# A change to a kernel

A Trainium2 kernel in raw Bass. Each change is traced through the code before it is run; then its result is given, and at the end why.

## The inputs

From the reference program:

~~~python
kernel_name = 'mk_decoder_postln_d2_seqx_r8_49f7e9'
~~~

The reference program's inputs, by name, type and shape:

~~~text
x: float32 [8, 56, 256]
ctx_2048: float32 [8, 1500, 256]
mask_BxS2_ik0: int32 [8, 1500]
L0_attn_Wq: float32 [256, 2048]
L0_attn_bq: float32 [2048]
L0_attn_Wk: float32 [256, 2048]
L0_attn_bk: float32 [2048]
L0_attn_Wv: float32 [256, 2048]
L0_attn_bv: float32 [2048]
L0_attn_Wo: float32 [2048, 256]
L0_attn_bo: float32 [256]
L0_xattn_Wq: float32 [256, 256]
L0_xattn_bq: float32 [256]
L0_xattn_Wkv: float32 [256, 512]
L0_xattn_bkv: float32 [512]
L0_xattn_Wp: float32 [256, 256]
L0_xattn_bp: float32 [256]
L0_ffn_w1: float32 [256, 256]
L0_ffn_w3: float32 [256, 256]
L0_ffn_w2: float32 [256, 256]
L0_ffn_wr: float32 [8, 256]
L1_attn_Wq: float32 [256, 256]
L1_attn_bq: float32 [256]
L1_attn_Wk: float32 [256, 256]
L1_attn_bk: float32 [256]
L1_attn_Wv: float32 [256, 256]
L1_attn_bv: float32 [256]
L1_attn_Wo: float32 [256, 256]
L1_attn_bo: float32 [256]
L1_xattn_Wq: float32 [256, 256]
L1_xattn_bq: float32 [256]
L1_xattn_Wk: float32 [256, 256]
L1_xattn_bk: float32 [256]
L1_xattn_Wv: float32 [256, 256]
L1_xattn_bv: float32 [256]
L1_xattn_Wo: float32 [256, 256]
L1_xattn_bo: float32 [256]
L1_xattn_ln_gamma: float32 [256]
L1_xattn_ln_beta: float32 [256]
L1_xattn_residual_scale: float32 []
L1_ffn_gate_weight: float32 [8, 256]
L1_ffn_gate_up_weights: float32 [8, 352, 256]
L1_ffn_down_weights: float32 [8, 256, 176]
L1_ffn_shared_gate_up: float32 [704, 256]
L1_ffn_shared_down: float32 [256, 352]
~~~

## The kernel

This version passes the check below. Parts that the changes do not touch are left out, as marked.

~~~python
import functools
from contextlib import ExitStack
import numpy as np
import concourse.bass as bass
from concourse import mybir
from concourse.alu_op_type import AluOpType as ALU
F32 = mybir.dt.float32
BF16 = mybir.dt.bfloat16
F16 = mybir.dt.float16
I16 = mybir.dt.int16
I32 = mybir.dt.int32
U32 = mybir.dt.uint32
ACT = mybir.ActivationFunctionType
AX = mybir.AxisListType
B, T, D, S = 8, 56, 256, 1500
# ... lines 16 to 18 left out
C2 = D // 128
KEYS = B * S
KP = 125
KT = KEYS // KP
H = 16
HD = D // H
# ... lines 25 to 29 left out
UNIT = 2 * KP
V_STEP = 2
UNITS = KEYS // UNIT
PAIRS = H // 2
BLOCK = 500
BLOCKS = KEYS // BLOCK
# ... lines 36 to 46 left out
HALF = S // 2
HALF_TILES = HALF // KP
HALF_UNITS = HALF // UNIT
# ... lines 50 to 52 left out
class Core:
# ... lines 54 to 68 left out
    def sems(self, prefix, names):
        return {n: self.sem(f"{prefix}_{n}") for n in names.split()}
def linker(engine, sem, before=0):
    done = [before]
# ... lines 73 to 79 left out
def keep_busy(nc, k, bank, n):
    for _ in range(n):
        nc.tensor.matmul(bank, k.ident_h[:], bcast(k.ident_h[:].unsqueeze(1), [128, 4, 128]), start=True, stop=True)
# ... lines 83 to 86 left out
        last = nc.vector.bn_stats(k.stats[:, t, :], k.sum[:, t, :])
    link(last)
    for t in range(TT):
        last = nc.vector.bn_aggr(k.mv[:, t, :], k.stats[:, t, :])
# ... lines 91 to 94 left out
        last = nc.vector.tensor_scalar(k.x_tok[:, t, :], k.sum[:, t, :], k.mv[:, t, 0:1],
                                       k.rstd[:, t:t + 1], ALU.subtract, ALU.mult)
# ... lines 97 to 108 left out
def norm_tensor(nc, pe, k, s, xT_psum, spare=None, fill=20):
    if spare is not None:
        keep_busy(nc, k, spare, fill)
    pe.wait_ge(s["x_ready"], 1)
# ... lines 113 to 119 stand in the diff
            if g >= 2:
                pe.wait_ge(s["shifted"], g - 1)
            for j, h in enumerate(heads):
                q, kk = score_operands(p, h)
                last = nc.tensor.matmul(sc[g % 2][0:TP, j * TP:(j + 1) * TP], q, kk,
                                        start=True, stop=True)
            last.then_inc(s["s_ready"], 1)
        if 2 <= g <= GROUPS + 1:
            i = g - 2
            pe.wait_ge(s["p_ready"], i + 1)
            if i >= 2:
                pe.wait_ge(s["pT_sbuf"], i - 1)
            for j in range(4):
                last = nc.tensor.transpose(pt[i % 2][0:TP, j * TP:(j + 1) * TP],
                                           k.prob[:, i % 2, j, :], k.ident[0:TP, 0:TP])
            last.then_inc(s["pT_ready"], 1)
        if g >= 3:
            i = g - 3
            pe.wait_ge(s["pT_sbuf"], i + 1)
            if i >= 2:
                pe.wait_ge(s["o_sbuf"], i - 1)
            for j in range(4):
# ... lines 142 to 150 stand in the diff
        ins.then_inc(s["t_link"], 1)
        dve.wait_ge(s["t_link"], n[0])
    for g in range(GROUPS + 1):
        if g < GROUPS:
            dve.wait_ge(s["s_ready"], g + 1)
            if g >= 2:
                dve.wait_ge(s["exp_done"], g - 1)
            n[0] += 1
            add_term(g, k.shift[:, g % 2, :, :], sc[g % 2]).then_inc(s["t_link"], 1)
            dve.wait_ge(s["t_link"], n[0])
            nc.vector.tensor_reduce(k.row[:, g % 2, 0:4], k.shift[:, g % 2], AX.X, ALU.max, negate=True)\
                .then_inc(s["shifted"], 1)
        if g >= 1:
            i = g - 1
            dve.wait_ge(s["exp_done"], i + 1)
            link(nc.vector.reciprocal(k.row[:, i % 2, 8:12], k.row[:, i % 2, 4:8]))
            if i >= 2:
                dve.wait_ge(s["pT_ready"], i - 1)
# ... lines 169 to 174 stand in the diff
            act.wait_ge(s["shifted"], g + 1)
            if g >= 2:
                act.wait_ge(s["p_ready"], g - 1)
# ... lines 178 to 197 left out
def layer0_attention(nc, k, d):
    k.phase = "a0"
    with ExitStack() as ctx:
        sb = lambda n, sh, dt=F32: ctx.enter_context(nc.sbuf_tensor(n, sh, dt))
# ... lines 202 to 209 left out
        mask = sb("a0_mask", [TP, TP])
# ... lines 211 to 215 left out
        ps = ctx.enter_context(nc.psum_tensor("a0_ps", [128, 8, 512], F32))
# ... lines 217 to 219 left out
        sc, pt, o = [ps[:, i, :] for i in (0, 1)], [ps[:, i, :] for i in (2, 3)], [ps[:, i, :] for i in (4, 5)]
        with nc.Block() as block:
# ... lines 222 to 271 left out
            def _(pe):
# ... lines 273 to 298 left out
                def score_operands(p, h):
# ... lines 300 to 303 left out
                def value_product(out, p, h, j, probs):
# ... lines 305 to 334 left out
            def _(dve):
# ... lines 336 to 339 left out
                for h in range(H):
                    dve.wait_ge(s["qk_ready"], 2 * h + 2)
                    nc.vector.tensor_scalar(k_T[:, h, :], ps[:, 2 * (h % 2) + 1, 0:TOKENS],
                                            bqk[:, 1, h:h + 1], None, ALU.add).then_inc(s["k_evac"], 1)
                for i in range(TT * 4):
                    t, n = i // 4, i % 4
                    dve.wait_ge(s["v_ready"], i + 1)
                    nc.vector.tensor_tensor(v[:, t, n * 512:(n + 1) * 512], ps[0:TP, 4 + i % 2, :],
                                            bv[:, n * 512:(n + 1) * 512], ALU.add).then_inc(s["v_evac"], 1)
                dve.wait_ge(s["mask"], 1)
                def add_term(g, out, scores):
# ... lines 351 to 356 left out
def load_keys(sp, k, pair, chunk):
    at = slice(chunk * CHUNK, (chunk + 1) * CHUNK)
    for side in range(2):
        h = 2 * pair + side
        for j, part in enumerate(K_PARTS):
            if part is not None:
                row = 64 * side + 16 * j
# ... lines 364 to 375 stand in the diff
FILLS = "pair", "low", "high"
# ... lines 377 to 387 stand in the diff
    return min(n, SHARED_FROM) + max(0, n - SHARED_FROM + 1) // 2
def folded_pair(T):
    pair, at = divmod(second(T) - BLOCKS - 2, BLOCKS)
    return pair if at == 0 and 0 <= pair < PAIRS - 1 else None
def steps(T):
    scoring, again = T < PAIRS * BLOCKS, 0 <= second(T) < PAIRS * BLOCKS
    sides = side_halves(T)
    for what, i in FIRST_ORDER if T < FIRST_PASS else ORDER:
        if what in FILLS and scoring or what in ("score", "total", "value") and again:
            yield what, i
        if (what, i) == ("pair", 0) and T % BLOCKS == 1 and 0 < T // BLOCKS <= PAIRS:
            yield "maxima", T // BLOCKS - 1
        if T < FIRST_PASS:
# ... lines 401 to 408 stand in the diff
    at, n = {}, 0
    for T in range(TIMES):
        for what, i in steps(T):
            if what == "pair":
                at[what, T, i] = n
                n += 2
            elif what == "low":
                at["one", T, 1], at["mixed", T, 0] = n, n + 1
                n += 2
# ... lines 418 to 424 stand in the diff
    return at
def taken_counts(place):
    kind = {n: what[0] for what, n in place.items()}
    kind.update({n + 1: "pair" for what, n in place.items() if what[0] == "pair"})
    counts, done = [], {"taken": 0, "placed": 0}
    for n in range(place["fold", PAIRS - 1] + 1):
        by = "placed" if kind[n] in ("maxima", "fold") else "taken"
        done[by] += 1
        counts.append((by, done[by]))
    return counts
def ring_banks(place):
    wide = min(n for what, n in place.items() if what[0] in ("pair", "one", "mixed") and what[1] >= FIRST_PASS)
    banks, before, last = [], [], {}
# ... lines 438 to 440 left out
        last[banks[n]] = n
    return banks, before
def layer0_cross_attention(nc, k, d):
    with ExitStack() as ctx:
        sb = lambda n, sh, dt=F32: ctx.enter_context(nc.sbuf_tensor(n, sh, dt))
# ... lines 446 to 476 left out
        q_heads = lambda x: x.rearrange("p t (h e) -> p (t h) e", e=HD)
# ... lines 478 to 487 left out
        fold = sb("c0_fold", [128, 2 * (HD + 1)])
        late = lambda np_, at, n: values[0:np_, KT * D // 2 + at:KT * D // 2 + at + n]
# ... lines 490 to 496 left out
        ctx_T = late(128, 0, 896).rearrange("p (c n) -> p c n", c=C2)
# ... lines 498 to 501 left out
        side_w = k.shared_w[:].rearrange("p (i c n) -> p i c n", i=2, c=C2)
        side_bk = sb("c0_sidebk", [128, C2])
        side_bv = k.shared_rows
        side_k = k_back_all[:, 0:K_SLOTS * C2 * UNIT].rearrange("p (s c n) -> p s c n", s=K_SLOTS, c=C2)
        side_v = halves_all[0:KP, 0:V_SLOTS * H * (HD + 1)]\
            .rearrange("p (s h e) -> p s h e", s=V_SLOTS, e=HD + 1)
        ps = ctx.enter_context(nc.psum_tensor("c0_ps", [128, 8, 512], F32))
        cs = k.sems("b0", "ones ones_row l0 l1 l2 kv k_max v_unit v_seen v_read k_scale k_inv k_int k_float k_back hi lo kT "
                   "placed stored vlink vzero v_reduced v_scale v_inv v_times v_int v_steps "
                   "q_load q q_link q_halves q_turned q_out q_stored")
# ... lines 512 to 515 left out
        ctx_src = d["ctx_T"].rearrange("(c p) n -> p c n", p=128)
# ... lines 517 to 520 left out
        side_loaded = s["side_l0"], s["side_l1"], s["side_l2"]
        k_stored = s["k_st0"], s["k_st1"], s["k_st2"]
        v_stored = s["v_st0"], s["v_st1"], s["v_st2"], s["v_st3"], s["v_st4"]
        y = ps[0:TP, 2:4, :].rearrange("p b (t n) -> p (b t) n", n=D)
        pv = ps[:, 3, 0:TOKENS]
        place = ring_places()
        taken = taken_counts(place)
        ring_bank, ring_before = ring_banks(place)
        ring = lambda n: ps[:, ring_bank[n], :]
        wide = HD + 1
        def rounds(engine, step, flush=lambda r: None, after={}):
# ... lines 532 to 540 left out
        def behind(work, r, u, lag):
            if u >= lag:
                work(r, u - lag)
            elif not (isinstance(r, int) and r == 0):
                work(r - 1, u - lag + IN_LOOP)
        def wait_unit(engine, sem, r, u, lag=0, per_unit=1):
            if isinstance(r, int) and r * IN_LOOP + u < lag:
                return
            engine.wait_ge(sem, per_unit * (r * IN_LOOP + (u - lag + 1)))
        with nc.Block() as block:
            @block.sync
# ... lines 552 to 560 stand in the diff
                def max_rows_of_ones(slot, third):
                    blocks = BLOCKS // 3
                    at = slice(third * blocks * BLOCK, (third + 1) * blocks * BLOCK)
                    for side in range(2):
                        row = 64 * side + MAX_ROW
# ... lines 566 to 571 left out
                def store(r, u):
                    if u % 2 == 0:
                        return
                    wait_unit(sp, cs["placed"], r, u)
# ... lines 576 to 602 left out
                def flush(r):
# ... lines 604 to 606 left out
                    for i in range(2):
                        sp.dma_start(side_w[:, i], d["c1_W"][1 + i].rearrange("(c p) n -> p c n", p=128))\
                            .then_inc(s["side_w"], 16)
                    sp.dma_start(side_bk[:], d["c1_bqk"][:, 1, :]).then_inc(s["side_w"], 16)
                    sp.dma_start(side_bv[:], d["c1_bv"].partition_broadcast(KP)).then_inc(s["side_w"], 16)
                    for m in range(ROW_SLOTS):
                        load_unit(m)
                    sp.wait_ge(cs["stored"], 2 * (UNITS // CHUNKS // 2) * 32)
# ... lines 615 to 620 left out
                def load_in_first_pass(T):
                    for c in (2, 3):
                        if T == 2 * c - 1:
                            sp.wait_ge(cs["stored"], (c + 1) * (UNITS // CHUNKS // 2) * 32)
# ... lines 625 to 631 left out
                for T in range(TIMES):
                    load_in_first_pass(T)
                    for part in side_halves(T):
# ... lines 635 to 650 stand in the diff
                                         side_v[:, j % V_SLOTS].rearrange("p h e -> p (h e)"))\
                                .then_inc(v_stored[j % V_SLOTS], 16)
                    if T == 2 * BLOCKS:
                        load_projection()
                    if 0 <= second(T) < PAIRS * BLOCKS:
                        pair, at = divmod(second(T), BLOCKS)
                        if at % (BLOCKS // CHUNKS) == BLOCKS // CHUNKS - 1 and pair + 2 < PAIRS:
# ... lines 658 to 666 stand in the diff
                nc.gpsimd.memset(fold[:], 0.0).then_inc(s["const"], 1)
                def scale_back(r, u):
                    wait_unit(pool, cs["k_float"], r, u)
                    nc.gpsimd.tensor_tensor(
                        k_back[:, u % 3].rearrange("p j (h e) -> p j h e", e=HD),
                        k_back[:, u % 3].rearrange("p j (h e) -> p j h e", e=HD),
                        bcast(k_scale[:, u % 3, :].rearrange("p (j h) -> p j h", j=2).unsqueeze(3),
                              [KP, 2, H, HD]), ALU.mult).then_inc(cs["k_back"], 1)
                def low(r, u):
# ... lines 676 to 685 left out
                for i in range(4):
                    pool.wait_ge(s["const"], i + 1)
                    of = slice((i % 2) * wide, (i % 2 + 1) * wide)
                    nc.gpsimd.affine_select(out=fold[:, of], in_=fold[:, of], compare_op=ALU.not_equal, fill=1.0,
                                            base=-32 * i, pattern=[[-1, wide]], channel_multiplier=1)\
                        .then_inc(s["const"], 1)
# ... lines 692 to 722 left out
            def _(pe):
                keep_busy(nc, k, ps[:, 7, :], 15)
                pe.wait_ge(cs["ones"], 1)
                def project(r, u):
# ... lines 727 to 729 left out
                    for kv in range(2):
                        of = slice(kv * D, (kv + 1) * D)
                        bank = ps[0:KP, 2 * (u % 3) + kv, :]
# ... lines 733 to 735 left out
                        for j in range(2):
                            for c in range(C2):
                                last = nc.tensor.matmul(bank[:, j * D:(j + 1) * D],
                                                        rows[:, u % 3, c, j * KP:(j + 1) * KP],
                                                        kv_w[:, c, of], start=False, stop=(c == C2 - 1),
                                                        skip_group_check=True)
# ... lines 742 to 775 left out
                def ring_free(n):
                    if ring_before[n] is not None:
                        by, count = taken[ring_before[n]]
                        pe.wait_ge(s[by], count)
# ... lines 780 to 804 left out
                def low_mixed(T):
# ... lines 806 to 810 left out
                    half_mixed(T, 0).then_inc(s["low"], 1)
                    first(T, 1, 1, n)
                def high_mixed(T):
                    n = place["one", T, 0]
                    ring_free(n)
                    pe.wait_ge(s["low"], T + 1)
                    half_mixed(T, 1).then_inc(s["given"], 1)
                    first(T, 1, 0, n)
                def maxima(pair):
# ... lines 820 to 827 left out
                    nc.tensor.matmul(ring(n)[MAX_ROW:MAX_ROW + 3, 384:448], row_parts[:, pair % 2, :, 3],
                                     k.ident_h[:, 0:64], start=True, stop=True)
                    nc.tensor.matmul(ring(n)[64 + MAX_ROW:64 + MAX_ROW + 3, 0:64], row_parts[:, pair % 2, :, 3],
                                     k.ident_h[:, 64:128], start=True, stop=True).then_inc(s["given"], 1)
                def side(part):
                    m, kind, half = part // 4, part // 2 % 2, part % 2
                    a = m % ROW_SLOTS
                    if part == 0:
# ... lines 836 to 851 stand in the diff
                                                    side_w[:, 0, c, half * 128:(half + 1) * 128],
                                                    rows[:, a, c, :], start=(c == 0), stop=(c == C2 - 1))
                        else:
                            last = nc.tensor.matmul(bank[0:KP, 0:D],
                                                    rows[:, a, c, half * KP:(half + 1) * KP],
                                                    side_w[:, 1, c, :], start=(c == 0), stop=(c == C2 - 1))
                    last.then_inc(done, 1)
                def score(n):
                    pair, tile = divmod(n, KT)
                    if tile == 0:
                        pe.wait_ge(s["placed"], taken[place["maxima", pair]][1])
# ... lines 863 to 870 left out
                def total_product(b):
# ... lines 872 to 875 left out
                    for g in range(4):
                        n = 2 * b + g // 2
                        last = nc.tensor.matmul(ps[32 * g:32 * g + 32, 3, 0:TOKENS], total[:],
                                                expo[:, n % SLOTS, g % 2, :], start=(at == 0), stop=False,
                                                skip_group_check=True)
                    last.then_inc(s["totals"], 1)
                def value_product(b):
# ... lines 883 to 886 left out
                    for g in range(4):
                        n, h = 2 * b + g // 2, 2 * pair + g % 2
                        last = nc.tensor.matmul(ps[32 * g:32 * g + HD, 3, 0:TOKENS],
                                                v_steps[:, n % KT, h * HD:(h + 1) * HD],
                                                probs[:, n % SLOTS, g % 2, :], start=False, stop=True,
                                                skip_group_check=True)
# ... lines 893 to 961 left out
            def _(dve):
# ... lines 963 to 1059 left out
                def first_values():
                    dve.wait_ge(cs["kT"], UNITS)
                    nc.vector.memset(side_v, 1.0).then_inc(s["side_ones"], 1)
                    dve.wait_ge(s["side_ones"], 3)
                    dve.wait_ge(s["side_w"], 64)
                    dve.wait_ge(cs["lo"], UNITS)
                def value_scale():
                    dve.wait_ge(cs["v_reduced"], 1)
                    nc.vector.tensor_scalar(k.v_scale[0:KP, :], v_reduced, 1.0 / 127.0, 1e-8, ALU.mult, ALU.max)\
                        .then_inc(cs["v_scale"], 1)
                    dve.wait_ge(cs["v_scale"], 1)
# ... lines 1071 to 1101 stand in the diff
                    if T == VALUES_AT:
                        value_scale()
                    for what, i in steps(T):
                        if what == "pair":
                            highest(place["pair", T, i], pair, i, at)
                            highest(place["pair", T, i] + 1, pair, 4 + i, at)
                        elif what == "low":
                            highest(place["one", T, 1], pair, 5, at)
# ... lines 1110 to 1118 left out
                        if at == 0 and T > 0 and what in FILLS:
                            if cut == 0:
                                dve.wait_ge(s["taken"], taken[last_maximum(pair - 1)][1])
# ... lines 1122 to 1146 left out
            def _(act):
# ... lines 1148 to 1198 left out
                def take_side_keys(j):
                    m, half = j // 2, j % 2
# ... lines 1201 to 1208 left out
                def place_maxima(pair):
                    n = place["maxima", pair]
                    act.wait_ge(s["given"], n + 1)
# ... lines 1212 to 1214 left out
                    last.then_inc(s["placed"], 1)
                def take_fold(pair):
                    n = place["fold", pair]
                    act.wait_ge(s["given"], n + 1)
                    nc.scalar.activation(out[:, pair].rearrange("p t a e -> p (t a e)"),
                                         ring(n)[0:TP, 0:TT * 2 * wide], ACT.Copy).then_inc(s["placed"], 1)
                def take_groups(pair):
                    act.wait_ge(s["pv"], (pair + 1) * (KT // 2))
                    if pair >= 2:
                        act.wait_ge(s["placed"], taken[place["fold", pair - 2]][1])
                    nc.scalar.activation(groups_out[:, pair % 2, :], pv, ACT.Copy).then_inc(s["pv_sb"], 1)
                def exponentials(n):
# ... lines 1227 to 1232 left out
                            act.wait_ge(s["rounded_late"], (n - SLOTS + 1 - SHARED_FROM) // 2)
                        act.wait_ge(s["totals"], (n - SLOTS) // 2 + 1)
                    nc.scalar.activation(expo[:, n % SLOTS], ps[0:KP, 4 + 2 * (n % 2):6 + 2 * (n % 2), 0:TOKENS],
# ... lines 1236 to 1242 stand in the diff
                            take_side_keys(j)
                        elif what == "maxima":
                            place_maxima(i)
                        elif what == "score":
# ... lines 1247 to 1255 left out
                nc.scalar.activation(ctx_T, ps[:, 0:2, 0:TOKENS], ACT.Copy).then_inc(s["ctxT_sb"], 1)
# ... lines 1257 to 1268 left out
        last = nc.vector.max(r[:, t, 16:24], r[:, t, 0:8])
    link(last)
    for t in range(TT):
        last = nc.vector.max_index(k.route_at[:, t, :], r[:, t, 16:24], r[:, t, 0:8])
# ... lines 1273 to 1287 left out
        sb = lambda n, sh, dt=F32: ctx.enter_context(nc.sbuf_tensor(n, sh, dt))
# ... lines 1289 to 1295 left out
        ps = ctx.enter_context(nc.psum_tensor("f0_ps", [128, 8, 512], F32))
# ... lines 1297 to 1376 left out
def layer1_attention(nc, k, d):
    k.phase = "a1"
    with ExitStack() as ctx:
        sb = lambda n, sh, dt=F32: ctx.enter_context(nc.sbuf_tensor(n, sh, dt))
# ... lines 1381 to 1383 left out
        q_heads = sb("a1_qheads", [128, C2, 8, TOKENS])
        v = sb("a1_v", [TP, TT, D])
        term = sb("a1_term", [TP, H, TP])
        place_i = sb("a1_placei", [TP, TP], I32)
        place = sb("a1_place", [TP, TP])
# ... lines 1389 to 1408 stand in the diff
                nc.gpsimd.iota(place_i[:].rearrange("p (b t) -> p b t", b=2), pattern=[[0, 2], [1, T]], base=0,
                               channel_multiplier=0).then_inc(s["const"], 1)
                pool.wait_ge(s["const"], 2)
                nc.gpsimd.affine_select(out=k.head_mask[:], in_=k.head_mask[:], compare_op=ALU.is_ge, fill=0.0,
                                        base=0, pattern=[[-HD, 8]], channel_multiplier=1).then_inc(s["const"], 1)
                nc.gpsimd.tensor_copy(place[:], place_i[:]).then_inc(s["mask"], 1)
                pool.wait_ge(s["const"], 3)
                nc.gpsimd.affine_select(out=k.head_mask[:], in_=k.head_mask[:], compare_op=ALU.is_ge, fill=0.0,
                                        base=HD - 1, pattern=[[HD, 8]], channel_multiplier=-1)\
                    .then_inc(s["head_mask"], 1)
                pool.wait_ge(s["mask"], 1)
                for h in range(H):
                    nc.gpsimd.tensor_scalar(term[:, h, :], place[:], float(-(T - 1)), float(np.float32(slopes[h])),
                                            ALU.add, ALU.mult).then_inc(s["const"], 1)
                pool.wait_ge(s["const"], 3 + H)
                nc.gpsimd.affine_select(out=term[:], in_=term[:], compare_op=ALU.is_ge, fill=MASKED, base=0,
                                        pattern=[[0, H], [-1, TP]], channel_multiplier=1).then_inc(s["const"], 1)
                pool.wait_ge(s["const"], 4 + H)
                nc.gpsimd.affine_select(out=term[:, :, 0:T], in_=term[:, :, 0:T], compare_op=ALU.is_ge,
                                        fill=MASKED, base=T - 1, pattern=[[0, H], [0, T]], channel_multiplier=-1)\
                    .then_inc(s["term"], 1)
                k.clear_sems(pool)
            @block.tensor
            def _(pe):
                for n in range(2):
# ... lines 1434 to 1438 left out
                    last.then_inc(s["qk"], 1)
                for t in range(TT):
                    for c in range(C2):
# ... lines 1442 to 1448 stand in the diff
                def score_operands(p, h):
                    return (q_heads[:, h // 8, h % 8, p * TP:(p + 1) * TP],
                            k_T[:, h // 8, p * TP:(p + 1) * TP])
# ... lines 1452 to 1458 stand in the diff
                pe.wait_ge(s["oT_sb"], 1)
                for t in range(TT):
                    for c in range(C2):
                        last = nc.tensor.matmul(y[:, t, :], o_T[:, c, t * TP:(t + 1) * TP], wo[:, c, :],
                                                start=(c == 0), stop=(c == C2 - 1))
                last.then_inc(s["y"], 1)
                norm_tensor(nc, pe, k, s, ps[:, 2:4, 0:TOKENS], ps[:, 5, :])
            @block.scalar
            def _(act):
                act.wait_ge(s["qk"], 1)
                for c in range(C2):
                    nc.scalar.activation(q_T[:, c, :], ps[:, c, 0:TOKENS], ACT.Identity,
                                         bias=bqk[:, 0, c:c + 1]).then_inc(s["q_sb"], 1)
                act.wait_ge(s["q_sb"], C2)
                act.wait_ge(s["head_mask"], 1)
                mask_heads(nc, k, q_heads, q_T).then_inc(s["q_heads"], 1)
                def place_output(g, bank):
                    h = 4 * (g % 4)
                    return nc.scalar.activation(o_rows[:, g // 4, h * HD:(h + 4) * HD], bank[0:TP, 0:4 * HD],
                                                ACT.Copy)
                attention_scalar(nc, act, k, s, pt, o, place_output)
                act.wait_ge(s["oT"], 1)
                nc.scalar.activation(o_T[:], ps[:, 0:2, 0:TOKENS], ACT.Copy).then_inc(s["oT_sb"], 1)
                norm_scalar(nc, act, k, s, ps[:, 2:4, 0:TOKENS])
# ... lines 1483 to 1488 stand in the diff
                    nc.vector.tensor_scalar(k_T[:, c, :], ps[:, 2 + c, 0:TOKENS], bqk[:, 1, c:c + 1], None,
                                            ALU.add).then_inc(s["k_sb"], 1)
                dve.wait_ge(s["v"], 1)
                nc.vector.tensor_tensor(v[:], v_ps, bcast(bv[:].unsqueeze(1), [TP, TT, D]), ALU.add)\
                    .then_inc(s["v_sb"], 1)
                dve.wait_ge(s["q_sb"], C2)
                dve.wait_ge(s["head_mask"], 1)
                nc.vector.tensor_tensor(q_heads[:, 0], bcast(q_T[:, 0:1, :], [128, 8, TOKENS]),
# ... lines 1497 to 1508 stand in the diff
    for h in range(8):
        last = nc.scalar.activation(q_heads[:, 1, h, :], q_T[:, 1, :], ACT.Copy, scale=k.head_mask[:, h:h + 1])
    return last
def layer1_cross_attention(nc, k, d):
    with ExitStack() as ctx:
        sb = lambda n, sh, dt=F32: ctx.enter_context(nc.sbuf_tensor(n, sh, dt))
# ... lines 1515 to 1519 left out
        q_heads = sb("c1_qheads", [128, C2, 8, TOKENS])
# ... lines 1521 to 1527 left out
        ctx_T = sb("c1_ctxT", [128, C2, TOKENS])
        delta = sb("c1_delta", [TP, TT, D])
        ps = ctx.enter_context(nc.psum_tensor("c1_ps", [128, 8, 512], F32))
        s = k.sems("c1", "q q_sb q_heads zero attend half_scored scored "
# ... lines 1532 to 1540 left out
        def bank(n, half):
            return ps[0:KP, 2 * (n % BUFFERS) + half, :]
        with nc.Block() as block:
# ... lines 1544 to 1550 left out
            def _(pe):
# ... lines 1552 to 1559 left out
                def score(n, group, c):
                    b, i = divmod(n, TILES)
                    half, at = divmod(i, HALF_TILES)
# ... lines 1563 to 1740 left out
    sb = lambda ctx, n, sh, dt=F32: ctx.enter_context(nc.sbuf_tensor(n, sh, dt))
    k.c1_weights = (sb(cross, "c1_w", [128, 2, C2, D]), sb(cross, "c1_bqk", [128, 2, C2]),
                    {n: sb(cross, f"c1_{n}", [KP, D]) for n in ("bo", "gamma", "beta")},
                    sb(cross, "c1_rs", [TP, 1]), sb(cross, "c1_maski", [KP, KT], I32))
# ... lines 1745 to 1764 left out
def load_half(sp, k, n):
    k_T, v = k.c1_kv
    parity, half = n // 2 % 2, n % 2
# ... lines 1768 to 1771 left out
    sb = lambda n, sh: ctx.enter_context(nc.sbuf_tensor(n, sh, F32))
# ... lines 1773 to 1786 left out
        at = (n - EC) * 128
        sp.dma_start(wd[0:size(n), n, :], d["f1_Sd"][at:at + size(n), :]).then_inc(loaded, 16)
EXPERT_LOADS = 6 + SC
def layer1_experts(nc, k, d):
    with ExitStack() as ctx:
        sb = lambda n, sh, dt=F32: ctx.enter_context(nc.sbuf_tensor(n, sh, dt))
# ... lines 1793 to 1799 left out
        ps = ctx.enter_context(nc.psum_tensor("f1_ps", [128, 8, 512], F32))
# ... lines 1801 to 1804 left out
        with nc.Block() as block:
# ... lines 1806 to 1820 left out
            def _(pe):
# ... lines 1822 to 1851 left out
                def down(n):
                    pe.wait_ge(s["inner"], n + 1)
                    for t in range(TT):
                        last = nc.tensor.matmul(y[:, t, :], inner[0:size(n), n % 2, t * TP:(t + 1) * TP],
                                                wd[0:size(n), n, :], start=(n == 0 and t % 2 == 0), stop=True,
                                                skip_group_check=True)
# ... lines 1858 to 1901 left out
def program(nc, k, d, phases=99):
    ctx = k.ctx
    sb = lambda n, sh, dt=F32: ctx.enter_context(nc.sbuf_tensor(n, sh, dt))
# ... lines 1905 to 1914 left out
    k.shared_w = sb("shared_w", [128, 4 * D])
    k.shared_rows = sb("shared_rows", [KP, D])
# ... lines 1917 to 1925 left out
    k.head_mask = sb("head_mask", [128, 8])
    k.q_parts = nc.dram_tensor("q_parts", (2, D, TOKENS), F16).ap()
    k.k_parts = nc.dram_tensor("k_parts", (2, D, KEYS), F16).ap()
    k.k1_T = nc.dram_tensor("k1_T", (2 * B, 128, C2, HALF), F32).ap()
    k.v1 = nc.dram_tensor("v1", (2 * B, KP, HALF_TILES, H * (HD + 1)), F32).ap()
# ... lines 1931 to 1997 left out
~~~

## The check

Each version is built for the chip and then run in the instruction-level simulator with its race detector on. The run must end, and the outputs must be finite and agree with the reference within bounds. A version can fail by a data race, a semaphore race, a deadlock, NaN or inf, wrong values, a read of memory that it has not written, or a refusal by the build. The simulator fills memory that was never written with NaN and refuses most reads of bytes that still belong to an earlier tile. The race detector takes semaphore waits and drains, with what follows from them, as order. Queue order serves between TensorE's matmuls and transposes, except in the row-tile case below; on another engine it does not order a compute instruction's write after an earlier compute instruction's read, whatever the distance. It also counts as data races, when nothing orders them, two engines on one PSUM bank and 32-partition quadrant, reads included; two matmuls from different row tiles of one tiling mode into one bank and quadrant; and two Pool instructions in which different Q7 cores both read or both write the same 16 partitions, the cores being counted from each operand's start partition. A wait on an engine's compute instruction covers its earlier compute instructions. Most reads of SBUF or PSUM bytes last written under another tensor's name are refused, padding included.

## Change 1, to the kernel above

~~~diff
--- before.py
+++ after.py
@@ -113,7 +113,7 @@
     transpose_rows(nc, k, xT_psum, k.x_tok).then_inc(s["xT_psum"], 1)
 ATT_SEMS = ("s_ready t_link shifted exp_done p_ready pT_ready pT_sbuf o_ready o_sbuf")
 GROUPS = TT * H // 4
-def attention_tensor(nc, pe, k, s, score_operands, value_product, sc, pt, o, spare=None):
+def attention_tensor(nc, pe, k, s, score_operands, value_product, sc, pt, o, between=None):
     for g in range(GROUPS + 3):
         if g < GROUPS:
             p, heads = g // 4, range(4 * (g % 4), 4 * (g % 4) + 4)
@@ -142,9 +142,9 @@
                 h = 4 * (i % 4) + j
                 last = value_product(o[i % 2], i // 4, h, j, k.probT[:, i % 2, j, :])
             last.then_inc(s["o_ready"], 1)
-        if spare is not None:
-            keep_busy(nc, k, spare, 2)
-def attention_vector(nc, dve, k, s, add_term, sc):
+        if between is not None:
+            between(g)
+def attention_vector(nc, dve, k, s, add_term, sc, between=None):
     n = [0]
     def link(ins):
         n[0] += 1
@@ -169,6 +169,8 @@
             nc.vector.tensor_tensor(k.prob[:, i % 2], k.expo[:, i % 2],
                                     bcast(k.row[:, i % 2, 8:12].unsqueeze(2), [TP, 4, TP]),
                                     ALU.mult).then_inc(s["p_ready"], 1)
+        if between is not None:
+            between(g)
 def attention_scalar(nc, act, k, s, pt, o, place_output):
     for g in range(GROUPS + 3):
         if g < GROUPS:
@@ -364,12 +366,12 @@
                 sp.dma_start(k.kx[row:row + 16, pair % 2, at], k.k_parts[part, h * HD:(h + 1) * HD, at])\
                     .then_inc(k.kx_loaded[pair % 2][chunk], 16)
 TIMES = (PAIRS + 1) * BLOCKS + LAG
-SIDE_FROM, SIDE_EARLY, SIDE_LATE, SIDE_HALVES = 2, 48, 0, 8
+SIDE_FROM, SIDE_EARLY, SIDE_LATE, SIDE_HALVES = 2, 42, 6, 7
 EARLY_PARTS = 4 * SIDE_EARLY
 K_SLOTS, V_SLOTS, ROW_SLOTS = 3, 5, 3
 FIRST_PASS = BLOCKS + LAG
-SIDE_PLACES = {("low", 0): 4, ("pair", 2): 4}
-LATE_SIDE_PLACE = "pair", 0
+SIDE_PLACES = {("low", 0): 4, ("pair", 2): 3}
+LATE_PARTS = 4 * SIDE_LATE
 FIRST_ORDER = (("pair", 0), ("low", 0), ("high", 0), ("pair", 2))
 ORDER = (("pair", 0), ("total", 0), ("low", 0), ("score", 0), ("score", 1), ("high", 0), ("total", 1), ("pair", 2),
          ("score", 2), ("value", 0), ("value", 1), ("score", 3))
@@ -377,11 +379,9 @@
 def second(T):
     return T - (BLOCKS + LAG)
 def side_halves(T):
-    late, early = T - PAIRS * BLOCKS, SIDE_HALVES * (T - SIDE_FROM)
+    early = SIDE_HALVES * (T - SIDE_FROM)
     if 0 <= early < EARLY_PARTS:
         return list(range(early, min(early + SIDE_HALVES, EARLY_PARTS)))
-    if 0 <= late < 4 * SIDE_LATE:
-        return [EARLY_PARTS + late]
     return []
 SHARED_FROM = (PAIRS - 1) * KT
 def pool_rounded(n):
@@ -401,8 +401,6 @@
             for _ in range(SIDE_PLACES.get((what, i), 0)):
                 if sides:
                     yield "side", sides.pop(0)
-        elif (what, i) == LATE_SIDE_PLACE and sides:
-            yield "side", sides.pop(0)
     if folded_pair(T) is not None:
         yield "fold", folded_pair(T)
 def ring_places():
@@ -418,7 +416,7 @@
             elif what == "high":
                 at["one", T, 0] = n
                 n += 1
-            elif what in ("maxima", "fold") or what == "side" and i >= EARLY_PARTS:
+            elif what in ("maxima", "fold"):
                 at[what, i] = n
                 n += 1
     at["fold", PAIRS - 1] = n
@@ -552,9 +550,7 @@
             def _(sp):
                 def load_unit(m):
                     before = m - ROW_SLOTS
-                    if before >= SIDE_EARLY:
-                        sp.wait_ge(s["given"], place["side", 4 * before + 3] + 1)
-                    elif before >= 0:
+                    if before >= 0:
                         sp.wait_ge(s["v_given"], 2 * before + 2)
                     sp.dma_start(rows[:, m % ROW_SLOTS], ctx_src[:, :, m * UNIT:(m + 1) * UNIT])\
                         .then_inc(side_loaded[m % ROW_SLOTS], 16)
@@ -635,16 +631,13 @@
                         m, kind, half = part // 4, part // 2 % 2, part % 2
                         if (kind, half) == (0, 0):
                             continue
-                        if part < EARLY_PARTS:
-                            sp.wait_ge(s["v_taken" if kind else "k_taken"], 2 * m + half + 1)
-                        else:
-                            sp.wait_ge(s["taken"], taken[place["side", part]][1])
+                        sp.wait_ge(s["v_taken" if kind else "k_taken"], 2 * m + half + 1)
                         if kind == 0:
                             at = m % HALF_UNITS * UNIT
                             sp.dma_start(k.k1_T[m // HALF_UNITS][:, :, at:at + UNIT], side_k[:, m % K_SLOTS])\
                                 .then_inc(k_stored[m % K_SLOTS], 16)
                         else:
-                            if half == 1 and m + ROW_SLOTS < UNITS:
+                            if half == 1 and m + ROW_SLOTS < SIDE_EARLY:
                                 load_unit(m + ROW_SLOTS)
                             j, at = 2 * m + half, m % HALF_UNITS * 2 + half
                             sp.dma_start(k.v1[m // HALF_UNITS][:, at, :],
@@ -658,9 +651,9 @@
                             sp.wait_ge(s["scored2"], pair * KT + (at + 1) * TILES_PER_BLOCK)
                             load_keys(sp, k, pair + 2, at // (BLOCKS // CHUNKS))
                 for a in range(K_SLOTS):
-                    sp.wait_ge(k_stored[a], UNITS // K_SLOTS * 16)
+                    sp.wait_ge(k_stored[a], SIDE_EARLY // K_SLOTS * 16)
                 for a in range(V_SLOTS):
-                    sp.wait_ge(v_stored[a], len(range(a, 2 * UNITS, V_SLOTS)) * 16)
+                    sp.wait_ge(v_stored[a], len(range(a, 2 * SIDE_EARLY, V_SLOTS)) * 16)
             @block.gpsimd
             def _(pool):
                 nc.gpsimd.memset(ones_row[:], 1.0 / UNSCALE).then_inc(cs["ones_row"], 1)
@@ -836,16 +829,11 @@
                         pe.wait_ge(s["side_w"], 64)
                     if part % 4 == 0:
                         pe.wait_ge(side_loaded[a], (m // ROW_SLOTS + 1) * 16)
-                    if part < EARLY_PARTS:
-                        bank, done = ps[:, 4 + 2 * kind + half, :], s["v_given" if kind else "k_given"]
-                        if m == 0 and kind == 1:
-                            pe.wait_ge(cs["placed"], UNITS)
-                        if m > 0:
-                            pe.wait_ge(s["v_taken" if kind else "k_taken"], 2 * (m - 1) + half + 1)
-                    else:
-                        n = place["side", part]
-                        bank, done = ring(n), s["given"]
-                        ring_free(n)
+                    bank, done = ps[:, 4 + 2 * kind + half, :], s["v_given" if kind else "k_given"]
+                    if m == 0 and kind == 1:
+                        pe.wait_ge(cs["placed"], UNITS)
+                    if m > 0:
+                        pe.wait_ge(s["v_taken" if kind else "k_taken"], 2 * (m - 1) + half + 1)
                     for c in range(C2):
                         if kind == 0:
                             last = nc.tensor.matmul(bank[:, 0:UNIT],
@@ -1071,31 +1059,18 @@
                     nc.vector.reciprocal(v_inv, k.v_scale[0:KP, :]).then_inc(cs["v_inv"], 1)
                 def take_side(part):
                     m, kind, half = part // 4, part // 2 % 2, part % 2
-                    if part < EARLY_PARTS:
-                        if kind == 0:
-                            return
-                        if part == 2:
-                            first_values()
-                        dve.wait_ge(s["v_given"], 2 * m + half + 1)
-                        bank, done = ps[:, 6 + half, :], s["v_taken"]
-                    else:
-                        n = place["side", part]
-                        dve.wait_ge(s["given"], n + 1)
-                        bank, done = ring(n), s["taken"]
                     if kind == 0:
-                        if m >= K_SLOTS and half == 0:
-                            dve.wait_ge(k_stored[m % K_SLOTS], (m // K_SLOTS) * 16)
-                        last = nc.vector.tensor_scalar(side_k[:, m % K_SLOTS, half, :], bank[:, 0:UNIT],
-                                                       side_bk[:, half:half + 1], None, ALU.add)
-                    else:
-                        j = 2 * m + half
-                        if j >= V_SLOTS:
-                            dve.wait_ge(v_stored[j % V_SLOTS], (j // V_SLOTS) * 16)
-                        last = nc.vector.tensor_tensor(
-                            side_v[:, j % V_SLOTS, :, 0:HD],
-                            bank[0:KP, 0:D].rearrange("p (h e) -> p h e", e=HD),
-                            side_bv[:].rearrange("p (h e) -> p h e", e=HD), ALU.add)
-                    last.then_inc(done, 1)
+                        return
+                    if part == 2:
+                        first_values()
+                    j = 2 * m + half
+                    dve.wait_ge(s["v_given"], j + 1)
+                    if j >= V_SLOTS:
+                        dve.wait_ge(v_stored[j % V_SLOTS], (j // V_SLOTS) * 16)
+                    nc.vector.tensor_tensor(
+                        side_v[:, j % V_SLOTS, :, 0:HD],
+                        ps[0:KP, 6 + half, 0:D].rearrange("p (h e) -> p h e", e=HD),
+                        side_bv[:].rearrange("p (h e) -> p h e", e=HD), ALU.add).then_inc(s["v_taken"], 1)
                 for T in range(TIMES):
                     pair, at = divmod(T, BLOCKS)
                     cut = 0
@@ -1236,7 +1211,7 @@
                                          ACT.Exp, scale=UNSCALE, bias=LN255).then_inc(s["exp"], 1)
                 for T in range(TIMES):
                     for what, i in steps(T):
-                        if what == "side" and i < EARLY_PARTS and i // 2 % 2 == 0:
+                        if what == "side" and i // 2 % 2 == 0:
                             j = 2 * (i // 4) + i % 2
                             if 0 <= j - KEYS_AHEAD < KT // V_STEP:
                                 value_steps(j - KEYS_AHEAD)
@@ -1389,20 +1364,58 @@
         o_rows = sb("a1_o", [TP, TT, D])
         o_T = sb("a1_oT", [128, C2, TOKENS])
         attention_buffers(nc, ctx, k)
+        side_rows = sb("a1_siderows", [128, 2, C2, UNIT])
+        side_k = sb("a1_sidek", [128, C2, UNIT])
+        side_v = sb("a1_sidev", [KP, 2, H, HD + 1])
+        side_w = k.shared_w[:].rearrange("p (i c n) -> p i c n", i=2, c=C2)
+        side_bk, side_bv = k.c1_weights[1][:, 1, :], k.shared_rows
         ps = ctx.enter_context(nc.psum_tensor("a1_ps", [128, 8, 512], F32))
-        s = k.sems("a1", "qk q_sb k_sb v v_sb q_heads const mask head_mask term o_all oT oT_sb y link "
+        s = k.sems("a1", "qk q_sb k_sb v v_sb q_heads const mask head_mask term side_l0 side_l1 side_given side_taken side_ones k_stored v_st0 v_st1 o_all oT oT_sb y link "
                    + ATT_SEMS + " " + NORM_SEMS)
         y = ps[0:TP, 6:8, :].rearrange("p b (t n) -> p (b t) n", n=D)
         v_ps = ps[0:TP, 4:6, :].rearrange("p b (t n) -> p (b t) n", n=D)
         sc, pt, o = [ps[:, i, :] for i in (0, 1)], [ps[:, i, :] for i in (2, 3)], [ps[:, i, :] for i in (4, 5)]
+        SIDES_FIRST, SIDE_STEPS = 2, 19
         slopes = [(2.0 ** (-2.0 ** -(np.log2(H) - 3))) ** (i + 1) for i in range(H)]
+        side_loaded, v_stored = (s["side_l0"], s["side_l1"]), (s["v_st0"], s["v_st1"])
+        side_bank = lambda i: ps[:, 7, 256 * (i % 2):256 * (i % 2) + 256]
+        ctx_src = d["ctx_T"].rearrange("(c p) n -> p c n", p=128)
+        def sides_after(g):
+            return min(LATE_PARTS, SIDES_FIRST + (g + 1) * LATE_PARTS // SIDE_STEPS)
+        def sides_at(g):
+            return range(sides_after(g - 1) if g > 0 else SIDES_FIRST, sides_after(g))
         with nc.Block() as block:
             @block.sync
             def _(sp):
+                def load_unit(m):
+                    if m >= 2:
+                        sp.wait_ge(s["side_given"], 4 * (m - 2) + 4)
+                    at = (SIDE_EARLY + m) * UNIT
+                    sp.dma_start(side_rows[:, m % 2], ctx_src[:, :, at:at + UNIT]).then_inc(side_loaded[m % 2], 16)
+                for m in range(2):
+                    load_unit(m)
                 for n in range(4):
                     load_half(sp, k, n)
                 for i in range(EXPERT_LOADS):
                     load_expert(sp, k, d, k.experts_loaded, i)
+                for part in range(LATE_PARTS):
+                    m, kind, half = part // 4, part // 2 % 2, part % 2
+                    unit = SIDE_EARLY + m
+                    if (kind, half) == (0, 0):
+                        continue
+                    sp.wait_ge(s["side_taken"], part + 1)
+                    if kind == 0:
+                        at = unit % HALF_UNITS * UNIT
+                        sp.dma_start(k.k1_T[unit // HALF_UNITS][:, :, at:at + UNIT], side_k[:])\
+                            .then_inc(s["k_stored"], 16)
+                    else:
+                        if half == 1 and m + 2 < SIDE_LATE:
+                            load_unit(m + 2)
+                        sp.dma_start(k.v1[unit // HALF_UNITS][:, unit % HALF_UNITS * 2 + half, :],
+                                     side_v[:, half].rearrange("p h e -> p (h e)")).then_inc(v_stored[half], 16)
+                sp.wait_ge(s["k_stored"], SIDE_LATE * 16)
+                for half in range(2):
+                    sp.wait_ge(v_stored[half], SIDE_LATE * 16)
             @block.gpsimd
             def _(pool):
                 nc.gpsimd.memset(k.head_mask[:], 1.0).then_inc(s["const"], 1)
@@ -1442,7 +1455,26 @@
                         last = nc.tensor.matmul(v_ps[:, t, :], k.x_T[:, c, t * TP:(t + 1) * TP], w[:, 2, c, :],
                                                 start=(c == 0), stop=(c == C2 - 1))
                 last.then_inc(s["v"], 1)
-                keep_busy(nc, k, ps[:, 7, :], 22)
+                def side(part):
+                    m, kind, half = part // 4, part // 2 % 2, part % 2
+                    if part % 4 == 0:
+                        pe.wait_ge(side_loaded[m % 2], (m // 2 + 1) * 16)
+                    if part >= 2:
+                        pe.wait_ge(s["side_taken"], part - 1)
+                    for c in range(C2):
+                        if kind == 0:
+                            last = nc.tensor.matmul(side_bank(part)[:, 0:UNIT],
+                                                    side_w[:, 0, c, half * 128:(half + 1) * 128],
+                                                    side_rows[:, m % 2, c, :], start=(c == 0), stop=(c == C2 - 1),
+                                                    skip_group_check=True)
+                        else:
+                            last = nc.tensor.matmul(side_bank(part)[0:KP, :],
+                                                    side_rows[:, m % 2, c, half * KP:(half + 1) * KP],
+                                                    side_w[:, 1, c, :], start=(c == 0), stop=(c == C2 - 1),
+                                                    skip_group_check=True)
+                    last.then_inc(s["side_given"], 1)
+                for part in range(SIDES_FIRST):
+                    side(part)
                 pe.wait_ge(s["q_heads"], C2)
                 pe.wait_ge(s["k_sb"], C2)
                 pe.wait_ge(s["v_sb"], 1)
@@ -1452,7 +1484,8 @@
                 def value_product(out, p, h, j, probs):
                     return nc.tensor.matmul(out[0:TP, j * HD:(j + 1) * HD], probs, v[:, p, h * HD:(h + 1) * HD],
                                             start=True, stop=True)
-                attention_tensor(nc, pe, k, s, score_operands, value_product, sc, pt, o, ps[:, 7, :])
+                attention_tensor(nc, pe, k, s, score_operands, value_product, sc, pt, o,
+                                 lambda g: [side(part) for part in sides_at(g)])
                 pe.wait_ge(s["o_sbuf"], GROUPS)
                 transpose_rows(nc, k, ps[:, 0:2, 0:TOKENS], o_rows).then_inc(s["oT"], 1)
                 keep_busy(nc, k, ps[:, 5, :], 4)
@@ -1483,6 +1516,20 @@
             @block.vector
             def _(dve):
                 link = linker(dve, s["link"])
+                def take_side(part):
+                    m, kind, half = part // 4, part // 2 % 2, part % 2
+                    dve.wait_ge(s["side_given"], part + 1)
+                    if m > 0 and (kind == 1 or half == 0):
+                        dve.wait_ge(v_stored[half] if kind == 1 else s["k_stored"], 16 * m)
+                    if kind == 0:
+                        last = nc.vector.tensor_scalar(side_k[:, half, :], side_bank(part)[:, 0:UNIT],
+                                                       side_bk[:, half:half + 1], None, ALU.add)
+                    else:
+                        last = nc.vector.tensor_tensor(
+                            side_v[:, half, :, 0:HD], side_bank(part)[0:KP, :].rearrange("p (h e) -> p h e", e=HD),
+                            side_bv[:].rearrange("p (h e) -> p h e", e=HD), ALU.add)
+                    last.then_inc(s["side_taken"], 1)
+                nc.vector.memset(side_v[:, :, :, HD:HD + 1], 1.0).then_inc(s["side_ones"], 1)
                 nc.vector.tensor_tensor(k.res[:], k.x_tok[:], bcast(bo[:].unsqueeze(1), [TP, TT, D]), ALU.add)
                 dve.wait_ge(s["qk"], 2)
                 for c in range(C2):
@@ -1497,12 +1544,18 @@
                                         bcast(k.head_mask[:].unsqueeze(2), [128, 8, TOKENS]), ALU.mult)\
                     .then_inc(s["q_heads"], 1)
                 dve.wait_ge(s["term"], 1)
+                dve.wait_ge(s["side_ones"], 1)
+                for part in range(SIDES_FIRST):
+                    take_side(part)
                 def add_term(g, out, scores):
                     h = 4 * (g % 4)
                     return nc.vector.scalar_tensor_tensor(
                         out, scores[0:TP, 0:4 * TP].rearrange("p (j t) -> p j t", j=4), 1.0 / np.sqrt(HD),
                         term[:, h:h + 4, :], ALU.mult, ALU.add)
-                attention_vector(nc, dve, k, s, add_term, sc)
+                attention_vector(nc, dve, k, s, add_term, sc,
+                                 lambda g: [take_side(part) for part in sides_at(g - 1)] if g > 0 else None)
+                for part in range(sides_after(GROUPS - 1), LATE_PARTS):
+                    take_side(part)
                 dve.wait_ge(s["y"], 1)
                 norm_vector(nc, dve, link, k, s, y)
 def mask_heads(nc, k, q_heads, q_T):
~~~

### Trace

1. The diff, hunk by hunk.
- `attention_tensor` and `attention_vector`: in the first, `spare` is replaced by a `between(g)` callback, and the second gains one; it is called at the end of each trip.
- Constants: `SIDE_EARLY, SIDE_LATE, SIDE_HALVES = 42, 6, 7`, so `EARLY_PARTS` = 168 and `LATE_PARTS` = 24; `SIDE_PLACES` becomes 4 + 3.
- `side_halves`, `steps`, `ring_places`: late sides leave the ring of the layer-0 cross attention.
- c0 sync: `load_unit`, store and final waits now cover 42 units. c0 tensor, vector and scalar lose their late branches.
- a1 buffers: new `side_rows`, `side_k`, `side_v`, `side_bank` (bank 7, two halves of 256 columns) and new semaphores.
- a1 sync loads and stores units 42 to 47; a1 tensor gains `side(part)` in place of `keep_busy` on bank 7; a1 vector gains `take_side`.

2. Does c0 still place every early part? `early = 7 * (T - 2)` stays below 168 for T = 2..25, giving 24 times of 7 parts, and `FIRST_ORDER` contains both `("low", 0)` (4 pops) and `("pair", 2)` (3 pops). The last list is `range(161, 168)`. The previous setting, 192 parts by 8, also ended at T = 25. The parts are all placed provided T = 25 is under `FIRST_PASS`; `LAG` is left out, but that end time is unchanged.

3. Do the c0 counts agree? `load_unit(m + ROW_SLOTS)` runs for m + 3 < 42, so slot a receives 14 loads, matching `m // ROW_SLOTS + 1` at m = 41. `side_k` slots get 42 / 3 = 14 stores each, so `SIDE_EARLY // K_SLOTS * 16` is met exactly. `side_v` has 84 halves over 5 slots, counted by the `range` expression. No removed producer leaves a waiter: `place["side", ...]` has no printed user left. On the scalar engine, j now ends at 83, so `value_steps` reaches 47 only if `KEYS_AHEAD` ≤ 36; that value is left out.

4. Are the a1 sources available? `side_w` is `k.shared_w` and `side_bv` is `k.shared_rows`, loaded in c0 from the c1 weights; whether a phase between reuses them lies in omitted lines. `side_bk` reads `k.c1_weights[1]`, whose load is also omitted. Nothing can be concluded there. The new SBUF is 4000 + 2000 + 2176 bytes per partition; the total cannot be formed.

5. Could the new callback deadlock? TP = 112 and TT = 4 follow from `TOKENS` being 448 (B·T) and 2·T = 56·2 rows, so `GROUPS` = 16 and there are 19 tensor trips. `sides_after(g) = min(24, 2 + (g+1)*24//19)`: g = 0 gives 3, g = 1 gives 4, g = 15 gives 22, g = 16 gives 23, g = 17 gives 24. The tensor side emits parts 0, 1 first, then 2 at g = 0, up to 23 at g = 17. The vector side takes 0, 1 first, then `sides_at(g - 1)` at g = 1..16, that is parts 2..21, then `range(22, 24)`. Both cover 24 parts in order.
At a middle trip, g = 8, `sides_after(7)` = 12 and `sides_after(8)` = 13: `side(12)` waits `side_taken >= 11`, so part 10 must be taken. Part 10 belongs to an earlier tensor trip (`sides_after(6)` = 10, so trip 7 holds 10 and 11), and the vector engine takes it at its g = 8, which needs `s_ready` 9, already issued by the tensor engine at the start of trip 8. No cycle appears in these printed waits.

6. SBUF reuse in a1. `side_rows[:, m % 2]` is refilled after `side_given >= 4*(m-2)+4`, so all four products of the old unit are complete. `side_k` for unit m is written after `k_stored >= 16*m`; the store goes out after part 4m+1 is taken (`side_taken >= part + 1`). `side_v[:, half]` waits `v_stored[half] >= 16*m`. The ones column is set before by the memset, with `dve.wait_ge(s["side_ones"], 1)`. The SBUF hand-offs close.

7. PSUM bank 7. `side_bank = lambda i: ps[:, 7, 256 * (i % 2):256 * (i % 2) + 256]` puts both halves in one 2 KiB bank: columns 0..255 and 256..511. Does the accumulation survive? Each part's two matmuls are consecutive, `start` on c = 0, and the earlier part is already finished. Clearing the other half's bits leaves its data intact, as the Trainium skill's PSUM page says `first_mm` clears bits, not data. The values survive the clearing.

8. Is the vector read ordered against the tensor write into the other half? The double buffer separates columns, but the Trainium skill's PSUM page says two engines on one bank and 32-partition quadrant collide even at disjoint columns. At the start the tensor engine runs `for part in range(SIDES_FIRST): side(part)`. For part 0 and part 1 the line `if part >= 2: pe.wait_ge(s["side_taken"], part - 1)` does not apply. The vector engine reads part 0 after `dve.wait_ge(s["side_given"], part + 1)`, that is 1. That covers the matmuls of part 0 only. Part 1's matmuls write columns 256..505 of bank 7 on partitions 0..127 while `tensor_scalar` may read columns 0..249 on partitions 0..127.

9. Could another wait order step 8's pair? Before `take_side(0)` the vector engine waits on `qk` and `v` (incremented by tensor work issued before `side(0)`), `q_sb`, `head_mask`, `term` and `side_ones`. None follows `side(1)`. In the other direction, `side(1)` waits on nothing from the vector engine. The pair is unordered.

10. The same holds later. `side(2)` waits `side_taken >= 1`, meaning part 0 taken; `take_side(1)` comes after it on the vector queue and reads bank 7 while `side(2)` writes there. In general `side(p)` waits for part p-2, never for p-1. For p = 2 the tensor waits before it (`q_heads`, `k_sb`, `v_sb`) concern vector instructions issued before `take_side(0)`, so they do not cover `take_side(1)`. The suspicion is confirmed.

11. The end of the phase has the same exposure. `y = ps[0:TP, 6:8, :]` includes bank 7. Before the `y` matmuls the tensor engine waits `o_sbuf` and `oT_sb`, both fed by the scalar engine; `side_taken >= 24` is awaited only on the sync queue. `take_side(23)` may still read bank 7 when y's third and fourth slices are written, a second unordered pair, here over the same columns.

12. Weighing. Counts, hand-offs and progress agree where printed. The decisive fault is the sharing of bank 7 between tensor writes and vector reads of the other half, unordered from parts 0 and 1 on whatever the timing. The exposure of `y` comes second. Omitted lines on `shared_w` and `c1_bqk` stay open and do not remove this fault. The forecast is a data race reported as a PSUM bank conflict in layer 1's self-attention.

Verdict before the run: it fails with a data race (chance of passing: 5 in 100).

### Result

The version failed with a data race.

~~~text
PsumBankConflict: PSUM bank conflict (core 0): DVE READ(a1_ps) and the earlier PE WRITE(a1_ps) both use PSUM bank 7, partitions 0-31, and nothing orders them: the earlier instruction is PE instruction #8215 and engine DVE is only synchronized with PE instructions through #8213.
Prior Instruction I-22560 :  PE Matmult out=[dt.float32@a1_ps_set+3840:[[4096, 128], [1, 250]]] in=[dt.float32@a1_siderows_set+250:[[1000, 128], [1, 250]], dt.float32@shared_w_set+384:[[1024, 128], [1, 128]]] start_tensor_calc=False stop_tensor_calc=True tile_size=(128, 128) tile_position=(0, 0)  update:S[a1_side_given]++1
Current Instruction I-23160 : DVE TensorScalarPtr wait:S[a1_side_given]>=1 out=[dt.float32@a1_sidek_set:[[500, 128], [1, 250]]] in=[dt.float32@a1_ps_set+3584:[[4096, 128], [1, 250]], dt.float32@c1_bqk_set+2:[[4, 128], [1, 1]]] op0=AluOpType.add reverse0=False op1=AluOpType.bypass reverse1=False apply_transpose=False is_tensor_scalar_addr=False is_scalar_tensor_tensor=False is_tensor_tensor_scan=False negate_second_output=False  update:S[a1_side_taken]++1
~~~

## Trying a fix

Steps 8 to 11 found this. PE #8215, `side(1)`, writes columns 256 to 505 of bank 7; the DVE `tensor_scalar` reads columns 0 to 249 after `a1_side_given` >= 1, which covers PE only through #8213. Alternate parts need separate banks, and `y` must await all 24 takes.

~~~diff
--- before.py
+++ after.py
@@ -1379,5 +1379,5 @@
         slopes = [(2.0 ** (-2.0 ** -(np.log2(H) - 3))) ** (i + 1) for i in range(H)]
         side_loaded, v_stored = (s["side_l0"], s["side_l1"]), (s["v_st0"], s["v_st1"])
-        side_bank = lambda i: ps[:, 7, 256 * (i % 2):256 * (i % 2) + 256]
+        side_bank = lambda i: ps[:, 6 + i % 2, 0:256]
         ctx_src = d["ctx_T"].rearrange("(c p) n -> p c n", p=128)
         def sides_after(g):
@@ -1487,4 +1487,5 @@
                 attention_tensor(nc, pe, k, s, score_operands, value_product, sc, pt, o,
                                  lambda g: [side(part) for part in sides_at(g)])
+                pe.wait_ge(s["side_taken"], LATE_PARTS)
                 pe.wait_ge(s["o_sbuf"], GROUPS)
                 transpose_rows(nc, k, ps[:, 0:2, 0:TOKENS], o_rows).then_inc(s["oT"], 1)
~~~

Parts p and p+1 now use banks 6 and 7, and `side(p)` already waits for part p-2, the last user of its bank. Printed users of both banks start at `y`, which now follows take 24. The new wait closes no cycle: all 24 products are issued before it, and the takes need nothing after it. Likely risks lie in left-out lines: the load of `c1_bqk`, reuse of `shared_w`, and `KEYS_AHEAD`. Chance of passing: 74 in 100.

The patched version passed the check.

The run confirms that the two hunks together pass; neither was tested alone, and the patched version was not run on a chip. The patch cures the fault and keeps the late parts in layer 1. Placed before `transpose_rows`, the added wait also holds the transposes and `keep_busy` behind the last takes, an overlap that a place just before the `y` products would keep. `c1_bqk`, `shared_w` and `KEYS_AHEAD` were guesses at left-out lines.

## Why change 1 failed

The PSUM page of the Trainium skill decides the case: two engines on one bank and quadrant collide even at disjoint columns, reads included. Before the change, `keep_busy` only wrote bank 7, from the tensor engine, so no vector read met it before `y`. If the accesses overlap in time, a chip raises `PSUM_COLLISION` and the vector read mostly returns wrong data (not run).

The trace in hindsight. The forecast was right. Step 8 decided it, and step 9 showed that no other wait orders the pair. Step 10 holds for the wait it names, but its "The same holds later" is too broad: tensor trips 3, 7 and 11 issue two parts each, and there the vector engine's next `s_ready` wait orders the second product before the first part's read. Trip 15 issues parts 20 and 21, which no `s_ready` wait orders so, because the vector engine makes none in its trip 16. Steps 2, 3 and 4 left `LAG`, `KEYS_AHEAD` and the loads of `shared_w` and `c1_bqk` open; the patched version keeps those lines, so the simulator settles them for this check. Step 11's second exposure, `y` written before `take_side(23)` is awaited, was real in the printed code but no run reported it (of the two slices of `y` that step 11 names, only the fourth lies on the columns of `take_side(23)`; the third lies on those of `take_side(22)`, which was not awaited either); the patched version removes it with `pe.wait_ge(s["side_taken"], LATE_PARTS)`.

To carry over. When a change double-buffers a hand-off between two engines in PSUM, check that the two buffers lie in different banks (or disjoint quadrants), or that waits order each access to one buffer against the other engine's access to the other, because a wait for the part two back does not order accesses to separate column halves of one bank.
